# A change to a kernel

A Trainium2 kernel in raw Bass. Each change is traced through the code before it is run; then its result is given, and at the end why.

## The inputs

From the reference program:

~~~python
kernel_name = 'mk_decoder_postln_d1_seqx_r8_10f5de'
~~~

The reference program's inputs, by name, type and shape:

~~~text
x: float32 [16, 128, 128]
ctx_1024: float32 [16, 77, 128]
L0_attn_W1: float32 [128, 128]
L0_attn_W2: float32 [128, 128]
L0_attn_W3: float32 [128, 128]
L0_attn_Wo: float32 [128, 128]
L0_xattn_Wq: float32 [128, 128]
L0_ffn_gate_w: float32 [128, 8]
L0_ffn_w1s: float32 [8, 128, 512]
L0_ffn_w2s: float32 [8, 512, 128]
L0_ffn_w3s: float32 [8, 128, 512]
~~~

## The kernel

This version passes the check below. Parts that the changes do not touch are left out, as marked.

~~~python
from contextlib import ExitStack
import numpy as np
import concourse.bass as bass
from concourse import mybir
F32 = mybir.dt.float32
BF16, F16 = mybir.dt.bfloat16, mybir.dt.float16
I32, U32 = mybir.dt.int32, mybir.dt.uint32
ALU = mybir.AluOpType
ACT = mybir.ActivationFunctionType
AXIS_X = mybir.AxisListType.X
B, S, E = 16, 128, 128
H, D = 8, 16
TL = S // H
L = 77
NE, I = 8, 512
C = I // 128
PAIRS = B // 2
EPS = 1e-5
EITHER_AT = 8
MASKED = -1e30
HEAD_SCALE, CROSS_SCALE = float(H) ** -0.5, float(E) ** -0.5
ROWS = B * S
SLOTS = 2 * ROWS // 128 + NE - 1
EXPERT_TILES = ROWS // 128
Y_ROWS = 2 * ROWS + SLOTS * 128
RING = 4
RUNS = (SLOTS - RING - 1) // RING
LAST_FROM = RING * (RUNS + 1)
COLUMNS = {"cos": TL, "sin": TL, "ident": 128, "before": 128, "same_before": 128, "same": NE, "lower": NE * NE,
           "tile_rows": EXPERT_TILES, "iota": 128, "token": B, "spare": SLOTS}
CONST_COLS = sum(COLUMNS.values())
def shape_constants():
# ... lines 33 to 35 left out
    parts = {
        "cos": cos, "sin": sin, "ident": row == col,
        "before": row < col,
        "same_before": (row // NE < col // NE) & (row % NE == col % NE),
        "same": row % NE == e[None, :],
        "lower": np.tile((e[None, :] < e[:, None]).reshape(1, -1), (128, 1)),
        "tile_rows": np.tile(128 * np.arange(EXPERT_TILES)[None, :], (128, 1)),
        "iota": np.tile(col, (128, 1)),
# ... lines 44 to 47 left out
def rope_tables():
    inv = (1.0 / np.float32(10000.0) ** (np.arange(0, D, 2, dtype=np.float32) / np.float32(D))).astype(np.float32)
    pos = (np.arange(TL)[None, :] * H + np.arange(H)[:, None]).astype(np.float32)
    ang = pos[:, None, :] * np.repeat(inv, 2)[None, :, None]
    ang = ang.astype(np.float32).reshape(H * D, TL)
    return np.cos(ang), np.sin(ang)
def build(nc, x, ctx_in, w_q, w_k, w_v, w_o, w_x, gate_w, w1s, w2s, w3s, consts, out):
    with ExitStack() as ctx:
        def sb(name, shape, dt=F32):
            return ctx.enter_context(nc.sbuf_tensor(name, shape, dt))
        def sem(name):
            return ctx.enter_context(nc.semaphore(name))
        def two(make, name, *a):
            return [make(f"{name}{n}", *a) for n in range(2)]
        def ring(make, name, *a):
            return [make(f"{name}{n}", *a) for n in range(RING)]
        qk_dram = nc.dram_tensor("qk_dram", (2, H, D, 2 * 2 * S), F32, kind="Internal").ap()
        v_dram = nc.dram_tensor("v_dram", (2, 2, S, E), F32, kind="Internal").ap()
        y_dram = nc.dram_tensor("y_dram", (Y_ROWS, E), F32, kind="Internal").ap()
        x2_dram = nc.dram_tensor("x2_dram", (B, S, E), F32, kind="Internal").ap()
        const = sb("const", [128, CONST_COLS])
        table, at = {}, 0
        for name, width in COLUMNS.items():
            table[name] = const[:, at:at + width]
            at += width
        rope_cos, rope_sin, ident = table["cos"], table["sin"], table["ident"]
        ident16 = sb("ident16", [128, 128], BF16)
        mask16 = sb("mask16", [128, 2, L], BF16)
        exponent = sb("exponent", [128, 2])
        w_nat = sb("w_nat", [128, 5, 128])
        w_proj = sb("w_proj", [128, 5, 128])
        wo_rows = sb("wo_rows", [128, H, TL])
        wo_t = sb("wo_t", [128, 128])
        wx_t = sb("wx_t", [128, 128])
        wx_gram = sb("wx_gram", [128, 128])
        gate = sb("gate", [128, NE])
        c_rows = two(sb, "c_rows", [L, 4, 128])
        c_t = two(sb, "c_t", [128, 4 * L])
        xk_all = sb("xk_all", [L, B, 128])
        xkk_all = sb("xkk_all", [128, B * L])
        x_all = sb("x_all", [128, B, 128])
        xs = two(sb, "xs", [128, 2, 128])
        x_t = two(sb, "x_t", [128, 256])
        cos_part = two(sb, "cos_part", [128, 512])
        sin_part = two(sb, "sin_part", [128, 512])
        qk_sb = two(sb, "qk_sb", [128, 512])
        qk_t = two(sb, "qk_t", [32 + D, H, 2, S])
        q_t = two(sb, "q_t", [32 + D, H, H, TL])
        v_sb = two(sb, "v_sb", [128, 2, 128])
        v_h = two(sb, "v_h", [128, 2, H, 2 * D])
        top, less_top = two(sb, "top", [128, 4]), two(sb, "less_top", [128, 4])
        e_sb = two(sb, "e_sb", [128, 4, 128])
# ... lines 100 to 121 left out
        either = sb("either", [128, B, NE])
# ... lines 123 to 136 left out
        from_now, to_now = ring(sb, "from_now", [128, 1], U32), two(sb, "to_now", [128, 1], U32)
        w1_sb, w3_sb = sb("w1_sb", [128, NE, I]), sb("w3_sb", [128, NE, I])
        w2_sb = sb("w2_sb", [128, NE, C, 128])
        xg = ring(sb, "xg", [128, 128])
        xg_t = two(sb, "xg_t", [128, 128])
# ... lines 142 to 151 left out
        bank = [ctx.enter_context(nc.psum_tensor(f"bank{n}", [128, 512], F32)) for n in range(8)]
        SCORE = bank[0:2]
        TURN = bank[2:4]
        PROJ, PROJ_ROT, MIX, OUTS = bank[4:8]
        MIX_A, MIX_B = MIX[:, 0:256], MIX[:, 256:512]
        AV = OUTS[:, 0:128]
        AV_T = [PROJ[:, 256:512], PROJ_ROT[:, 256:512]]
        Y = [PROJ[:, 0:128], PROJ_ROT[:, 0:128]]
        LOGITS = PROJ[:, 128:128 + 2 * NE]
        TOTAL, PLACE, COUNT, TABLE = bank[0][:, 0:128], bank[1][:, 0:128], bank[2][:, 0:NE], bank[3][:, 0:2 * SLOTS]
        HID1, HID3, INNER_T, XG_T, Y_SLOT = bank[0:2], bank[2:4], bank[4:6], bank[6][:, 0:128], bank[7][:, 0:128]
        var1_made, var2_made = sem("var1_made"), sem("var2_made")
        const_in, w_in, gate_in = sem("const_in"), sem("w_in"), sem("gate_in")
        consts_made, ones_made, wo_ordered = sem("consts_made"), sem("ones_made"), sem("wo_ordered")
        w_turned, w_copied = sem("w_turned"), sem("w_copied")
        c_in = two(sem, "c_in")
        c_turned, c_copied, c_made, c_kept = sem("c_turned"), sem("c_copied"), sem("c_made"), sem("c_kept")
        x_all_in, x_in = sem("x_all_in"), two(sem, "x_in")
        xt_ps, xt_sb = sem("xt_ps"), sem("xt_sb")
        qk_ps, v_ps, rope_parts, roped, v_rows = sem("qk_ps"), sem("v_ps"), sem("rope_parts"), sem("roped"), sem("v_rows")
        qk_stored, qk_placed, q_ordered = two(sem, "qk_stored"), two(sem, "qk_placed"), sem("q_ordered")
        v_stored, v_placed = two(sem, "v_stored"), two(sem, "v_placed")
        score_ps, top_found, bias_made, exped = sem("score_ps"), sem("top_found"), sem("bias_made"), sem("exped")
        et_ps, et_sb, av_ps, rcp_made, o_made = sem("et_ps"), sem("et_sb"), sem("av_ps"), sem("rcp_made"), sem("o_made")
        av_copied, avt_ps = sem("av_copied"), sem("avt_ps")
        y_ps, y_added, stats1_made, mv1_made, rstd1_made, x1_made = (
            sem("y_ps"), sem("y_added"), sem("stats1_made"), sem("mv1_made"), sem("rstd1_made"), sem("x1_made"))
        x1t_ps, x1t_sb, xscore_ps, xtop_found, xbias_made = sem("x1t_ps"), sem("x1t_sb"), sem("xscore_ps"), sem("xtop_found"), sem("xbias_made")
        xexped, xet_ps, xet_sb, xo_ps, xsum_step = sem("xexped"), sem("xet_ps"), sem("xet_sb"), sem("xo_ps"), sem("xsum_step")
        res2_made, stats2_made, mv2_made, rstd2_made, x2_made = (
# ... lines 182 to 185 left out
        hot_made, hot_used, table_ps, lists_made, ones_set = sem("hot_made"), sem("hot_used"), sem("table_ps"), sem("lists_made"), sem("ones_set")
        experts_in, from_copied, to_copied = sem("experts_in"), sem("from_copied"), sem("to_copied")
        gathered, scattered = ring(sem, "gathered"), two(sem, "scattered")
        xgt_ps, xgt_sb, hid1_ps, hid3_ps, gated_made, inner_made = (
            sem("xgt_ps"), sem("xgt_sb"), sem("hid1_ps"), sem("hid3_ps"), sem("gated_made"), sem("inner_made"))
        innert_ps, innert_sb, yslot_ps, yslot_sb = sem("innert_ps"), sem("innert_sb"), sem("yslot_ps"), sem("yslot_sb")
        rows_in = two(sem, "rows_in")
        weighed, res3_made, stats3_made, mv3_made, pool_step3, rstd3_made, out_made = (
            sem("weighed"), sem("res3_made"), sem("stats3_made"), sem("mv3_made"), sem("pool_step3"), sem("rstd3_made"), sem("out_made"))
        out_stored = two(sem, "out_stored")
        waits_met = {e.engine: sem(f"waits_met_{n}") for n, e in enumerate((nc.sync, nc.vector, nc.gpsimd))}
        def wait_alone(engine, semaphore, value):
            engine.wait_ge(semaphore, value)
            engine.sem_inc(waits_met[engine.engine], 1)
        block = ctx.enter_context(nc.Block())
        @block.sync
        def _(sp):
            sp.dma_start(const[:, :], consts).then_inc(const_in, 16)
            for n, w in enumerate((w_q, w_k, w_v, w_o, w_x)):
                sp.dma_start(w_nat[:, n, :], w).then_inc(w_in, 16)
            def load_context(u, slot):
                sp.dma_start(c_rows[slot][:, :, :], ctx_in[bass.ds(4 * u, 4)].rearrange("b l e -> l b e")).then_inc(c_in[slot], 16)
            def load_x_all():
                sp.dma_start(x_all[:, :, :], x.rearrange("b t e -> t b e")).then_inc(x_all_in, 16)
            def load_x(n, slot):
                sp.dma_start(xs[slot][:, :, :], x[bass.ds(2 * n, 2)].rearrange("b t e -> t b e")).then_inc(x_in[slot], 16)
            load_context(0, 0)
            load_x(0, 0)
            load_context(1, 1)
            sp.dma_start(gate[:, :], gate_w).then_inc(gate_in, 16)
            load_x(1, 1)
            load_x_all()
            for u in range(2, 4):
                sp.wait_ge(c_turned, u - 1)
                load_context(u, u % 2)
            def rearrange(n, slot, k):
                wait_alone(sp, roped, n + 1)
                if k >= 1:
                    wait_alone(sp, qk_placed[slot], 32 * k)
                sp.dma_start(qk_dram[slot].rearrange("j d t -> (j d) t"), qk_sb[slot][:, :]).then_inc(qk_stored[slot], 16)
                wait_alone(sp, v_rows, n + 1)
                if k >= 1:
                    wait_alone(sp, v_placed[slot], 16 * H * k)
                sp.dma_start(v_dram[slot].rearrange("b t c -> t b c"), v_sb[slot][:, :, :]).then_inc(v_stored[slot], 16)
                wait_alone(sp, qk_stored[slot], 16 * k + 16)
                if k >= 1:
                    wait_alone(sp, score_ps, 4 * (n - 1))
                else:
                    wait_alone(sp, ones_made, 4)
                for b in range(2):
                    sp.dma_start(qk_t[slot][32 * b:32 * b + D, :, :, :].rearrange("d j w t -> d j (w t)"),
                                 qk_dram[slot][:, :, b * 256:(b + 1) * 256].rearrange("j d t -> d j t")).then_inc(qk_placed[slot], 16)
                wait_alone(sp, v_stored[slot], 16 * k + 16)
                if k >= 1:
                    wait_alone(sp, av_ps, 4 * (n - 1))
                for j in range(H):
                    sp.dma_start(v_h[slot][j * TL:(j + 1) * TL, :, :, 0:D],
                                 v_dram[slot][:, :, j * D:(j + 1) * D].rearrange("b (h t) d -> t b h d", h=H)).then_inc(v_placed[slot], 16)
            def store_x2(u, slot):
                wait_alone(sp, x2_made, 2 * u + 2)
                sp.dma_start(x2_dram[bass.ds(2 * u, 2)].rearrange("b t e -> t b e"), x2[slot][:, :, :]).then_inc(x2_stored[slot], 16)
            rearrange(0, 0, 0)
            sp.dma_start(w1_sb[:, :, :], w1s.rearrange("e h i -> h e i")).then_inc(experts_in, 16)
            sp.dma_start(w3_sb[:, :, :], w3s.rearrange("e h i -> h e i")).then_inc(experts_in, 16)
            sp.dma_start(w2_sb[:, :, :, :], w2s.rearrange("e (c p) h -> p e c h", c=C)).then_inc(experts_in, 16)
            def pair(u, slot, k, age, has_next, has_after):
                if has_after:
                    wait_alone(sp, xt_ps, u + 1)
                    load_x(u + 2, slot)
                if has_next:
                    rearrange(u + 1, 1 - slot, k + slot)
                if age >= 2:
                    store_x2(u - 2, slot)
            pair(0, 0, 0, 0, True, True)
            pair(1, 1, 0, 1, True, True)
            with sp.Fori(0, 2) as i:
                pair(2 * i + 2, 0, i + 1, 2, True, True)
                pair(2 * i + 3, 1, i + 1, 3, True, True)
            pair(6, 0, 3, 6, True, False)
            pair(7, 1, 3, 7, False, False)
            store_x2(6, 0)
            store_x2(7, 1)
            sp.wait_ge(x2_stored[0], 16 * 4)
            sp.wait_ge(x2_stored[1], 16 * 4)
            def load_rows(u, slot, k):
                if k is not None:
                    wait_alone(sp, res3_made, 2 * (u - 1))
                for choice in range(2):
                    sp.dma_start(y_rows[slot][:, choice, :, :], y_dram[bass.ds(2 * S * u + choice * ROWS, 2 * S), :].rearrange("(b t) e -> t b e", b=2))\
                      .then_inc(rows_in[slot], 16)
                sp.dma_start(x2_rows[slot][:, :, :], x2_dram[bass.ds(2 * u, 2)].rearrange("b t e -> t b e")).then_inc(rows_in[slot], 16)
            def store_rows(u, slot):
                wait_alone(sp, out_made, 2 * u + 2)
                sp.dma_start(out[bass.ds(2 * u, 2)].rearrange("b t e -> t b e"), out_rows[slot][:, :, :]).then_inc(out_stored[slot], 16)
            sp.wait_ge(scattered[0], 16 * ((SLOTS + 1) // 2))
            sp.wait_ge(scattered[1], 16 * (SLOTS // 2))
# ... lines 282 to 288 left out
            store_rows(PAIRS - 1, 1)
            sp.wait_ge(out_stored[0], 16 * PAIRS // 2)
            sp.wait_ge(out_stored[1], 16 * PAIRS // 2)
        @block.tensor
        def _(pe):
            pe.wait_ge(const_in, 16)
            pe.wait_ge(w_in, 80)
            for n in range(3):
                mm = pe.transpose(TURN[0][:, n * 128:(n + 1) * 128], w_nat[:, n, :], ident)
            pe.wait_ge(wo_ordered, 1)
            pe.transpose(TURN[1][:, 0:128], wo_rows[:, :, :].rearrange("e j t -> e (j t)"), ident)
            pe.transpose(TURN[1][:, 128:256], w_nat[:, 4, :], ident)
            pe.matmul(TURN[1][:, 256:384], w_nat[:, 4, :], w_nat[:, 4, :], start=True, stop=True).then_inc(w_turned, 1)
            pe.wait_ge(w_copied, 2)
            def context(u, slot, m):
                pe.wait_ge(c_in[slot], 16 * m + 16)
                for b in range(4):
                    mm = pe.transpose(SCORE[slot][:, b * L:(b + 1) * L], c_rows[slot][:, b, :], ident[0:L, 0:L])
                mm.then_inc(c_turned, 1)
                pe.wait_ge(c_copied, u + 1)
                if u >= 1:
                    pe.wait_ge(c_kept, 2 * u)
                for b in range(4):
                    pe.matmul(TURN[0][0:L, b * 128:(b + 1) * 128], c_t[slot][:, b * L:(b + 1) * L], wx_t[:, :], start=True, stop=True)
                pe.matmul(TURN[1][:, 0:4 * L], wx_gram[:, :], c_t[slot][:, :], start=True, stop=True).then_inc(c_made, 1)
            for u in range(4):
                context(u, u % 2, u // 2)
            pe.wait_ge(c_kept, 8)
            def turn_x(n, slot, k, first):
                if first:
                    if n >= 1:
                        pe.wait_ge(v_rows, n)
                else:
                    pe.wait_ge(res2_made, 2 * (n - 2))
                pe.wait_ge(x_in[slot], 16 * k + 16)
                for b in range(2):
                    mm = pe.transpose(MIX_A[:, b * 128:(b + 1) * 128], xs[slot][:, b, :], ident)
                mm.then_inc(xt_ps, 1)
            def project(n, slot, rotated, age):
                pe.wait_ge(xt_sb, n + 1)
                if age >= 1:
                    pe.wait_ge(y_added, 2 * (n - 1) - 1 + rotated)
                bank = (PROJ, PROJ_ROT)[rotated]
                pe.matmul(bank[:, 0:256], w_proj[:, rotated, :], x_t[slot][:, :], start=True, stop=True)
                pe.matmul(bank[:, 256:512], w_proj[:, 2 + rotated, :], x_t[slot][:, :], start=True, stop=True).then_inc(qk_ps, 1)
            def project_v(n, slot):
                pe.wait_ge(xt_sb, n + 1)
                for b in range(2):
                    mm = pe.matmul(MIX_B[:, b * 128:(b + 1) * 128], x_t[slot][:, b * 128:(b + 1) * 128], w_proj[:, 4, :], start=True, stop=True)
                mm.then_inc(v_ps, 1)
            def scores(u, slot, k, g, first):
                G = 4 * u + g
# ... lines 341 to 345 left out
                for h in range(4):
                    head, rows = (g % 2) * 4 + h, slice(32 * (g // 2), 32 * (g // 2) + D)
                    mm = pe.matmul(SCORE[g % 2][:, h * 128:(h + 1) * 128], q_t[slot][rows, head, :, :].rearrange("d j t -> d (j t)"),
                                   qk_t[slot][rows, :, 1, head * TL:(head + 1) * TL], start=True, stop=True)
                mm.then_inc(score_ps, 1)
            def turn_e(u, g, first):
                G = 4 * u + g
                pe.wait_ge(exped, G + 1)
                if not (first and g < 2):
                    pe.wait_ge(et_sb, G - 1)
                for h in range(4):
                    mm = pe.transpose(TURN[g % 2][:, h * 128:(h + 1) * 128], e_sb[g % 2][:, h, :], ident)
                mm.then_inc(et_ps, 1)
            def times_v(u, slot, k, g, first):
                G, b = 4 * u + g, g // 2
                if g == 0:
                    pe.wait_ge(v_placed[slot], 16 * H * (k + 1))
                pe.wait_ge(et_sb, G + 1)
                if not (first and g == 0):
                    pe.wait_ge(av_copied, G)
                for h in range(4):
                    mm = pe.matmul(AV[32 * h:32 * (h + 1), :], v_h[slot][:, b, (g % 2) * 4 + h, :], e_t[g % 2][:, h, :], start=True, stop=True)
                mm.then_inc(av_ps, 1)
            def turn_av(u, g, projected=None, last=False):
                G = 4 * u + g
                if g == 0:
                    pe.wait_ge(rope_parts, 2 * projected)
                    if last:
                        pe.wait_ge(y_added, 2 * u)
                pe.wait_ge(av_copied, G + 1)
                pe.transpose(AV_T[g // 2][:, 128 * (g % 2):128 * (g % 2 + 1)], av_sb[g % 2][:, :], ident).then_inc(avt_ps, 1)
            def mix_rows(u, b):
                pe.wait_ge(o_made, 2 * u + b + 1)
                pe.matmul(Y[b], wo_t[:, :], o_sb[b][:, :], start=True, stop=True).then_inc(y_ps, 1)
            def cross_turn(u, slot, rows_of_v, turned):
                pe.wait_ge(v_rows, rows_of_v)
                if turned is not None:
                    pe.wait_ge(x2t_sb, turned)
                pe.wait_ge(x1_made, 2 * u + 2)
                for b in range(2):
                    mm = pe.transpose(MIX_A[:, b * 128:(b + 1) * 128], x1[slot][:, b, :], ident)
                mm.then_inc(x1t_ps, 1)
            def cross_scores(u):
                pe.wait_ge(x1t_sb, u + 1)
                for b in range(2):
                    to = MIX_B[:, b * L:(b + 1) * L]
                    pe.matmul(to, x1_t[:, b * 128:(b + 1) * 128], xkk_all[:, bass.ds((2 * u + b) * L, L)], start=True, stop=False)
                    mm = pe.matmul(to, ident16[:, :], mask16[:, b, :], start=False, stop=True)
                mm.then_inc(xscore_ps, 1)
            def cross_turn_e(u):
                pe.wait_ge(xexped, u + 1)
                for b in range(2):
                    mm = pe.transpose(MIX_A[0:L, b * 128:(b + 1) * 128], xe_sb[:, b, :], ident)
                mm.then_inc(xet_ps, 1)
            def cross_times_v(u):
                pe.wait_ge(xet_sb, u + 1)
                for b in range(2):
                    mm = pe.matmul(MIX_B[:, b * 128:(b + 1) * 128], xe_t[:, b * 128:(b + 1) * 128],
                                   xk_all[:, bass.ds(2 * u + b, 1), :].rearrange("l b e -> l (b e)"), start=True, stop=True)
                mm.then_inc(xo_ps, 1)
            def turn_x2(u, slot, rows_of_v, last=False):
                pe.wait_ge(v_rows, rows_of_v)
                if last:
                    pe.wait_ge(res2_made, 2 * u + 2)
                pe.wait_ge(x2_made, 2 * u + 2)
                for b in range(2):
                    mm = pe.transpose(MIX_A[:, b * 128:(b + 1) * 128], x2[slot][:, b, :], ident)
                mm.then_inc(x2t_ps, 1)
            def route(u):
                pe.wait_ge(x2t_sb, u + 1)
                for b in range(2):
                    mm = pe.matmul(LOGITS[:, b * NE:(b + 1) * NE], x2_t[:, b * 128:(b + 1) * 128], gate[:, :], start=True, stop=True)
                mm.then_inc(logit_ps, 1)
            turn_x(0, 0, 0, True)
            project(0, 0, 0, 0)
            project(0, 0, 1, 0)
            project_v(0, 0)
            pe.wait_ge(gate_in, 16)
            def pair(u, slot, k, age, has_next):
                first = age == 0
                scores(u, slot, k, 0, first)
                if age >= 1:
                    turn_av(u - 1, 3)
                if has_next:
                    turn_x(u + 1, 1 - slot, k + slot, age < 2)
                scores(u, slot, k, 1, first)
                if has_next:
                    project(u + 1, 1 - slot, 0, age)
                if age >= 1:
                    mix_rows(u - 1, 1)
                if has_next:
                    project_v(u + 1, 1 - slot)
                    project(u + 1, 1 - slot, 1, age)
                turn_e(u, 0, first)
                scores(u, slot, k, 2, first)
                turn_e(u, 1, first)
                if age >= 2:
                    turn_x2(u - 2, slot, u + 2 if has_next else u + 1, not has_next)
                scores(u, slot, k, 3, first)
                times_v(u, slot, k, 0, first)
                if age >= 1:
                    cross_turn(u - 1, 1 - slot, u + 2 if has_next else u + 1, None if age < 2 else u - 1)
                turn_e(u, 2, first)
                if age >= 1:
                    cross_scores(u - 1)
                turn_av(u, 0, u + 2 if has_next else u + 1, not has_next)
                times_v(u, slot, k, 1, first)
                turn_e(u, 3, first)
                if age >= 1:
                    cross_turn_e(u - 1)
                if age >= 2:
                    route(u - 2)
                turn_av(u, 1)
                times_v(u, slot, k, 2, first)
                if age >= 1:
                    cross_times_v(u - 1)
                mix_rows(u, 0)
                turn_av(u, 2)
                times_v(u, slot, k, 3, first)
# ... lines 465 to 498 left out
            def turn_rows(s, ring, k):
                pe.wait_ge(gathered[ring], 16 * k + 16)
                pe.transpose(XG_T, xg[ring][:, :], ident).then_inc(xgt_ps, 1)
            def hidden(s, slot, expert, to, w_sb, done):
                mm = pe.matmul(to[slot][:, :], xg_t[slot][:, :], w_sb[:, bass.ds(expert, 1), :].rearrange("h a i -> h (a i)"), start=True, stop=True)
                mm.then_inc(done, 1)
            def down(s, slot, expert, first):
                pe.wait_ge(innert_sb, s + 1)
                if not first:
                    pe.wait_ge(yslot_sb, s)
                for c in range(C):
                    mm = pe.matmul(Y_SLOT, inner_t[slot][:, c, :], w2_sb[:, bass.ds(expert, 1), c, :].rearrange("i a h -> i (a h)"),
                                   start=(c == 0), stop=(c == C - 1))
                mm.then_inc(yslot_ps, 1)
            def turn_inner(s, slot):
                pe.wait_ge(inner_made, s + 1)
                for c in range(C):
                    mm = pe.transpose(INNER_T[slot][:, c * 128:(c + 1) * 128], inner[slot][:, c * 128:(c + 1) * 128], ident)
                mm.then_inc(innert_ps, 1)
            def tile(s, ring, k, age, expert, expert_before, has_next):
                slot = ring % 2
                pe.wait_ge(xgt_sb, s + 1)
                hidden(s, slot, expert, HID1, w1_sb, hid1_ps)
                hidden(s, slot, expert, HID3, w3_sb, hid3_ps)
                if has_next:
                    turn_rows(s + 1, (ring + 1) % RING, k + (ring + 1) // RING)
                if age >= 2:
                    down(s - 2, slot, expert_before, age < 3)
                if age >= 1:
                    turn_inner(s - 1, 1 - slot)
            def tiles_from(s, k, count, age, before, last=False):
                experts = list(before)
                for n in range(count):
                    experts.append(pe.value_load(expert_of[0:1, bass.ds(s + n, 1)], min_val=0, max_val=NE - 1))
                    tile(s + n, n, k, min(age + n, RING), experts[-1], experts[-3], not (last and n == count - 1))
                return experts[-2:]
            pe.wait_ge(lists_made, 1)
            pe.wait_ge(experts_in, 48)
            turn_rows(0, 0, 0)
            held = [pe.alloc_register(f"expert_before{n}") for n in range(2)]
            def hold(experts):
                for register, expert in zip(held, experts):
                    pe.reg_mov(register, expert)
            def experts_held():
                return [pe.snap(bass.RuntimeValue.of_register_unchecked(r)).with_bounds(min_val=0, max_val=NE - 1) for r in held]
            hold(tiles_from(0, 0, RING, 0, [None, None]))
            with pe.Fori(0, RUNS) as i:
                hold(tiles_from(RING * i + RING, i + 1, RING, RING, experts_held()))
            experts = tiles_from(LAST_FROM, RUNS + 1, SLOTS - LAST_FROM, RING, experts_held(), True)
            down(SLOTS - 2, (SLOTS - 2) % 2, experts[0], False)
            turn_inner(SLOTS - 1, (SLOTS - 1) % 2)
            down(SLOTS - 1, (SLOTS - 1) % 2, experts[1], False)
        @block.scalar
        def _(act):
            act.wait_ge(w_turned, 1)
            act.copy(wo_t[:, :], TURN[1][:, 0:128])
            act.copy(wx_t[:, :], TURN[1][:, 128:256])
            act.copy(wx_gram[:, :], TURN[1][:, 256:384]).then_inc(w_copied, 1)
            def context(u, slot):
                act.wait_ge(c_turned, u + 1)
                act.copy(c_t[slot][:, :], SCORE[slot][:, 0:4 * L]).then_inc(c_copied, 1)
                act.wait_ge(c_made, u + 1)
                act.copy(xk_all[:, bass.ds(4 * u, 4), :], TURN[0][0:L, :].rearrange("l (b e) -> l b e", b=4)).then_inc(c_kept, 1)
            for u in range(4):
                context(u, u % 2)
            def copy_x_t(n, slot):
                act.wait_ge(xt_ps, n + 1)
                act.copy(x_t[slot][:, :], MIX_A).then_inc(xt_sb, 1)
            def copy_v(n, slot, k):
                act.wait_ge(v_ps, n + 1)
                if k is not None:
                    act.wait_ge(v_stored[slot], 16 * k)
                act.copy(v_sb[slot][:, :, :], MIX_B.rearrange("t (b c) -> t b c", b=2)).then_inc(v_rows, 1)
            def exp(u, g, first):
                G = 4 * u + g
                act.wait_ge(bias_made, G + 1)
                if not (first and g < 2):
                    act.wait_ge(et_ps, G - 1)
                for h in range(4):
                    last = act.activation(e_sb[g % 2][:, h, :], SCORE[g % 2][:, h * 128:(h + 1) * 128], ACT.Exp,
                                          bias=less_top[g % 2][:, h:h + 1], scale=HEAD_SCALE)
                last.then_inc(exped, 1)
            def copy_e_t(u, g, first):
                G = 4 * u + g
                act.wait_ge(et_ps, G + 1)
                if not (first and g < 2):
                    act.wait_ge(av_ps, G - 1)
                act.copy(e_t[g % 2][:, :, :], TURN[g % 2][:, :].rearrange("k (h q) -> k h q", h=4)).then_inc(et_sb, 1)
            def cross_copy_x1(u):
                act.wait_ge(x1t_ps, u + 1)
                act.copy(x1_t[:, :], MIX_A).then_inc(x1t_sb, 1)
            def cross_exp(u):
                act.wait_ge(xbias_made, u + 1)
                for b in range(2):
                    last = act.activation(xe_sb[:, b, :], MIX_B[:, b * L:(b + 1) * L], ACT.Exp, bias=xless_top[:, b:b + 1], scale=CROSS_SCALE)
                last.then_inc(xexped, 1)
            def cross_copy_e(u):
                act.wait_ge(xet_ps, u + 1)
                act.copy(xe_t[:, :], MIX_A[0:L, :]).then_inc(xet_sb, 1)
            def copy_x2_t(u):
                act.wait_ge(x2t_ps, u + 1)
                act.copy(x2_t[:, :], MIX_A).then_inc(x2t_sb, 1)
            def order_q(n, slot, k):
                act.wait_ge(qk_placed[slot], 32 * k + 32)
                act.copy(q_t[slot][:, :, :, :], qk_t[slot][:, :, 0, :].rearrange("d j (h t) -> d h j t", h=H)).then_inc(q_ordered, 1)
            copy_x_t(0, 0)
            copy_v(0, 0, None)
            order_q(0, 0, 0)
            def copy_av(u, g, first):
                G = 4 * u + g
                act.wait_ge(av_ps, G + 1)
                if not (first and g < 2):
                    act.wait_ge(avt_ps, G - 1)
                act.copy(av_sb[g % 2][:, :], AV).then_inc(av_copied, 1)
            def pair(u, slot, k, age, has_next):
                first = age == 0
                if has_next:
                    copy_x_t(u + 1, 1 - slot)
                exp(u, 0, first)
                exp(u, 1, first)
                if has_next:
                    copy_v(u + 1, 1 - slot, None if first else k + slot)
                copy_e_t(u, 0, first)
                copy_e_t(u, 1, first)
                if age >= 2:
                    copy_x2_t(u - 2)
                exp(u, 2, first)
                copy_av(u, 0, first)
                if age >= 1:
                    cross_copy_x1(u - 1)
                exp(u, 3, first)
                copy_e_t(u, 2, first)
                if age >= 1:
                    cross_exp(u - 1)
                copy_av(u, 1, first)
                copy_e_t(u, 3, first)
                if age >= 1:
                    cross_copy_e(u - 1)
                copy_av(u, 2, first)
                if has_next:
                    order_q(u + 1, 1 - slot, k + slot)
                copy_av(u, 3, first)
# ... lines 641 to 656 left out
            def copy_rows(s, slot):
                act.wait_ge(xgt_ps, s + 1)
                act.copy(xg_t[slot][:, :], XG_T).then_inc(xgt_sb, 1)
            def copy_inner(s, slot, age):
                act.wait_ge(innert_ps, s + 1)
                if age >= 2:
                    act.wait_ge(yslot_ps, s - 1)
                act.copy(inner_t[slot][:, :, :], INNER_T[slot][:, :].rearrange("i (c t) -> i c t", c=C)).then_inc(innert_sb, 1)
            def tile(s, slot, age, has_next):
                act.wait_ge(hid1_ps, s + 1)
                if age >= 2:
                    act.wait_ge(inner_made, s - 1)
                act.activation(gated[slot][:, :], HID1[slot][:, :], ACT.Silu).then_inc(gated_made, 1)
                if has_next:
                    copy_rows(s + 1, 1 - slot)
                if age >= 1:
                    copy_inner(s - 1, 1 - slot, age - 1)
# ... lines 674 to 681 left out
            def normalise3(u, slot, stored):
                act.wait_ge(rstd3_made, u + 1)
                if stored is not None:
                    act.wait_ge(out_stored[slot], stored)
                for b in range(2):
                    act.activation(out_rows[slot][:, b, :], res3[slot][:, b, :], ACT.Identity, bias=shift3[slot][:, b:b + 1],
                                   scale=rstd3[slot][:, b:b + 1]).then_inc(out_made, 1)
# ... lines 689 to 692 left out
                    normalise3(2 * i + 2 + slot, slot, 16 * (i + 1))
        @block.vector
        def _(dve):
            dve.wait_ge(w_in, 80)
            dve.tensor_copy(wo_rows[:, :, :], w_nat[:, 3, :].rearrange("e (t j) -> e j t", j=H)).then_inc(wo_ordered, 1)
            dve.wait_ge(w_turned, 1)
            for w, n in ((0, 0), (2, 1), (4, 2)):
                dve.tensor_copy(w_proj[:, w, :], TURN[0][:, n * 128:(n + 1) * 128])
            for w, n in ((1, 0), (3, 1)):
                pairs_of = w_proj[:, w, :].rearrange("e (i two) -> e i two", two=2)
                turned = TURN[0][:, n * 128:(n + 1) * 128].rearrange("e (i two) -> e i two", two=2)
                dve.tensor_scalar(pairs_of[:, :, 0:1], turned[:, :, 1:2], -1.0, None, ALU.mult)
                last = dve.tensor_copy(pairs_of[:, :, 1:2], turned[:, :, 0:1])
            last.then_inc(w_copied, 1)
            for slot in range(2):
                dve.memset(v_h[slot][:, :, :, D + 1:], 0.0)
                dve.memset(v_h[slot][:, :, :, D:D + 1], 1.0).then_inc(ones_made, 1)
                dve.memset(qk_t[slot][:, :, :, :], 0.0).then_inc(ones_made, 1)
            for u in range(4):
                dve.wait_ge(c_made, u + 1)
                dve.tensor_copy(xkk_all[:, 4 * L * u:4 * L * (u + 1)], TURN[1][:, 0:4 * L]).then_inc(c_kept, 1)
            def rope(n, slot, k):
                for m, (part, ps, table) in enumerate(((cos_part, PROJ, rope_cos), (sin_part, PROJ_ROT, rope_sin))):
                    dve.wait_ge(qk_ps, 2 * n + 1 + m)
                    dve.tensor_tensor(part[slot][:, :].rearrange("c (h t) -> c h t", t=TL), ps[:, :].rearrange("c (h t) -> c h t", t=TL),
                                      table.rearrange("c (o t) -> c o t", o=1).to_broadcast([128, 512 // TL, TL]), ALU.mult).then_inc(rope_parts, 1)
                dve.wait_ge(rope_parts, 2 * n + 2)
                if k is not None:
                    dve.wait_ge(qk_stored[slot], 16 * k)
                total, cos, sin = [p[slot][:, :] for p in (qk_sb, cos_part, sin_part)]
                dve.tensor_tensor(total.rearrange("c (b w t) -> c w b t", b=2, w=2), cos.rearrange("c (w b t) -> c w b t", b=2, w=2),
                                  sin.rearrange("c (w b t) -> c w b t", b=2, w=2), ALU.add).then_inc(roped, 1)
            def maximum(u, g, first):
                G = 4 * u + g
                s = SCORE[g % 2][:, :].rearrange("q (h k) -> q h k", h=4)
                dve.wait_ge(score_ps, G + 1)
                dve.tensor_reduce(top[g % 2][:, :], s, AXIS_X, ALU.max).then_inc(top_found, 1)
                dve.wait_ge(top_found, G + 1)
                dve.tensor_scalar(less_top[g % 2][:, :], top[g % 2][:, :], -HEAD_SCALE, None, ALU.mult).then_inc(bias_made, 1)
            def keep_logits(u):
                dve.wait_ge(logit_ps, u + 1)
                dve.tensor_copy(logits[:, bass.ds(2 * u, 2), :], LOGITS.rearrange("t (b e) -> t b e", b=2)).then_inc(logit_sb, 1)
            def normalise_heads(u, b, first, routed=None):
                N = 2 * u + b
# ... lines 737 to 746 left out
            def norm1(u, slot, b, first):
                N = 2 * u + b
                dve.wait_ge(y_ps, N + 1)
                dve.tensor_tensor(res1[:, b, :], Y[b], x_all[:, bass.ds(N, 1), :].rearrange("t b e -> t (b e)"), ALU.add).then_inc(y_added, 1)
                dve.wait_ge(y_added, N + 1)
                dve.bn_stats(stats1[:, b, :], res1[:, b, :]).then_inc(stats1_made, 1)
# ... lines 753 to 756 left out
            def apply1(u, slot, b, first):
                dve.wait_ge(rstd1_made, 2 * u + b + 1)
                if not first:
                    dve.wait_ge(x1t_ps, u - 1)
                dve.tensor_scalar(x1[slot][:, b, :], res1[:, b, :], mv1[:, b, 0:1], rstd1[:, b:b + 1], ALU.subtract, ALU.mult).then_inc(x1_made, 1)
            def cross_maximum(u, first):
                s = MIX_B[:, 0:2 * L].rearrange("q (b k) -> q b k", b=2)
                dve.wait_ge(xscore_ps, u + 1)
                dve.tensor_reduce(xtop[:, :], s, AXIS_X, ALU.max).then_inc(xtop_found, 1)
                dve.wait_ge(xtop_found, u + 1)
                dve.tensor_scalar(xless_top[:, :], xtop[:, :], -CROSS_SCALE, None, ALU.mult).then_inc(xbias_made, 1)
            def cross_sum(u):
                dve.wait_ge(xexped, u + 1)
                dve.tensor_reduce(xsum[:, :], xe_sb[:, :, :], AXIS_X, ALU.add).then_inc(xsum_step, 1)
                dve.wait_ge(xsum_step, 2 * u + 1)
                dve.reciprocal(xrcp[:, :], xsum[:, :]).then_inc(xsum_step, 1)
# ... lines 773 to 781 left out
                    dve.bn_stats(stats2[:, b, :], res2[:, b, :]).then_inc(stats2_made, 1)
                for b in range(2):
                    wait_alone(dve, stats2_made, 2 * u + b + 1)
                    dve.bn_aggr(mv2[:, b, :], stats2[:, b, :]).then_inc(mv2_made, 1)
                dve.wait_ge(mv2_made, 2 * u + 2)
                dve.tensor_scalar(var2[:, :].rearrange("t (b o) -> t b o", o=1), mv2[:, :, 1:2], EPS, None, ALU.add).then_inc(var2_made, 1)
            def apply2(u, slot, k, first):
                dve.wait_ge(rstd2_made, u + 1)
                if not first:
                    dve.wait_ge(x2_stored[slot], 16 * k)
                    dve.wait_ge(x2t_ps, u - 1)
                for b in range(2):
                    dve.tensor_scalar(x2[slot][:, b, :], res2[:, b, :], mv2[:, b, 0:1], rstd2[:, b:b + 1], ALU.subtract, ALU.mult).then_inc(x2_made, 1)
            rope(0, 0, None)
            dve.wait_ge(x_all_in, 16)
            def pair(u, slot, k, age, has_next):
                first = age == 0
                maximum(u, 0, first)
                if age >= 1:
                    normalise_heads(u - 1, 1, age < 2)
                maximum(u, 1, first)
                if age >= 1:
                    norm1(u - 1, 1 - slot, 1, age < 2)
                if has_next:
                    rope(u + 1, 1 - slot, k + slot if age >= 1 else None)
                if age >= 2:
                    apply2(u - 2, slot, k - 1, age < 4)
                maximum(u, 2, first)
                if age >= 1:
                    apply1(u - 1, 1 - slot, 0, age < 3)
                    apply1(u - 1, 1 - slot, 1, age < 3)
                maximum(u, 3, first)
                if age >= 1:
                    cross_maximum(u - 1, False)
                    cross_sum(u - 1)
                normalise_heads(u, 0, first, u - 2 if age >= 2 else None)
                if age >= 1:
                    norm2(u - 1, 1 - slot)
                norm1(u, slot, 0, first)
# ... lines 821 to 839 left out
            def step(instruction):
                instruction.then_inc(route_step, 1)
            def spread(a, shape):
                return a.to_broadcast(shape)
# ... lines 844 to 922 left out
            dve.wait_ge(route_step, 38)
            step(dve.tensor_scalar(expert_of[:, :], expert_f[:, :], float(NE - 1), None, ALU.min))
            dve.wait_ge(hot_used, 2 * B)
            step(dve.tensor_copy(taken[:, :, :], TABLE.rearrange("p (c s) -> p c s", c=2)))
# ... lines 927 to 940 left out
            def product_of(s, slot, age):
                dve.wait_ge(hid3_ps, s + 1)
                dve.wait_ge(gated_made, s + 1)
                if age >= 2:
                    dve.wait_ge(innert_ps, s - 1)
                dve.tensor_tensor(inner[slot][:, :], gated[slot][:, :], HID3[slot][:, :], ALU.mult).then_inc(inner_made, 1)
            def keep_y(s, slot, k):
                dve.wait_ge(yslot_ps, s + 1)
                if k is not None:
                    dve.wait_ge(scattered[slot], 16 * k)
                dve.tensor_copy(y_sb[slot][:, :], Y_SLOT).then_inc(yslot_sb, 1)
            def tile(s, slot, k, age):
                product_of(s, slot, age)
                if age >= 2:
                    keep_y(s - 2, slot, None if age < 4 else k - 1)
# ... lines 956 to 963 left out
            def add_rows(u, slot, k, age):
                dve.wait_ge(rows_in[slot], 48 * (k + 1))
                if age >= 2:
                    dve.wait_ge(out_made, 2 * (u - 1))
                for b in range(2):
                    for c, before in ((0, x2_rows), (1, res3)):
                        if c == 1:
                            dve.wait_ge(weighed, 2 * u + b + 1)
                        dve.scalar_tensor_tensor(out=res3[slot][:, b, :], in0=y_rows[slot][:, c, b, :], scalar=share[:, c, bass.ds(2 * u + b, 1)],
                                                 in1=before[slot][:, b, :], op0=ALU.mult, op1=ALU.add).then_inc((weighed, res3_made)[c], 1)
                for b in range(2):
                    dve.wait_ge(res3_made, 2 * u + b + 1)
                    dve.bn_stats(stats3[slot][:, b, :], res3[slot][:, b, :]).then_inc(stats3_made, 1)
                for b in range(2):
                    wait_alone(dve, stats3_made, 2 * u + b + 1)
                    dve.bn_aggr(mv3[slot][:, b, :], stats3[slot][:, b, :]).then_inc(mv3_made, 1)
            add_rows(0, 0, 0, 0)
            add_rows(1, 1, 0, 1)
            with dve.Fori(0, PAIRS // 2 - 1) as i:
                add_rows(2 * i + 2, 0, i + 1, 2)
                add_rows(2 * i + 3, 1, i + 1, 3)
        @block.gpsimd
        def _(pool):
            pool.memset(mask16[:, :, :], 0.0).then_inc(consts_made, 1)
            pool.wait_ge(consts_made, 1)
            pool.affine_select(out=mask16[:, :, :], in_=mask16[:, :, :], compare_op=ALU.is_ge, fill=MASKED, base=0,
                               pattern=[[0, 2], [-1, L]], channel_multiplier=1).then_inc(consts_made, 1)
            pool.memset(exponent[:, :], -0.5).then_inc(consts_made, 1)
            pool.wait_ge(consts_made, 3)
            pool.wait_ge(const_in, 16)
            pool.tensor_copy(ident16[:, :], ident).then_inc(consts_made, 1)
            def root1(u, b):
                pool.wait_ge(var1_made, 2 * u + b + 1)
                pool.tensor_tensor(rstd1[:, b:b + 1], var1[:, b:b + 1], exponent[:, 0:1], ALU.pow).then_inc(rstd1_made, 1)
            def root2(u):
                pool.wait_ge(var2_made, u + 1)
                pool.tensor_tensor(rstd2[:, :], var2[:, :], exponent[:, :], ALU.pow).then_inc(rstd2_made, 1)
            def pair(u, slot, k, age, has_next):
                if age >= 1:
                    root1(u - 1, 1)
                if age >= 1:
                    root2(u - 1)
                root1(u, 0)
# ... lines 1007 to 1013 left out
            def gather(s, at, age):
                if age >= RING:
                    pool.wait_ge(xgt_ps, s - RING + 1)
                pool.tensor_copy(from_now[at][:, :], from_row[:, bass.ds(s, 1)]).then_inc(from_copied, 1)
                wait_alone(pool, from_copied, s + 1)
                pool.indirect_dma_start(out=xg[at][:, :], out_offset=None, in_=x2_dram.rearrange("b t e -> (b t) e"),
                                        in_offset=bass.IndirectOffsetOnAxis(ap=from_now[at][:, :], axis=0)).then_inc(gathered[at], 16)
            def scatter(s, slot):
                pool.wait_ge(yslot_sb, s + 1)
                pool.tensor_copy(to_now[slot][:, :], to_row[:, bass.ds(s, 1)]).then_inc(to_copied, 1)
                wait_alone(pool, to_copied, s + 1)
                pool.indirect_dma_start(out=y_dram, out_offset=bass.IndirectOffsetOnAxis(ap=to_now[slot][:, :], axis=0),
                                        in_=y_sb[slot][:, :], in_offset=None).then_inc(scattered[slot], 16)
            pool.wait_ge(lists_made, 1)
# ... lines 1028 to 1055 left out
_INS = ["x", "ctx_1024", "L0_attn_W1", "L0_attn_W2", "L0_attn_W3", "L0_attn_Wo", "L0_xattn_Wq",
        "L0_ffn_gate_w", "L0_ffn_w1s", "L0_ffn_w2s", "L0_ffn_w3s"]
def kernel(**inputs):
# ... lines 1059 to 1062 left out
    for name in _INS + ["shape_constants"]:
        a = shape_constants() if name == "shape_constants" else np.ascontiguousarray(inputs[name])
        arrays[f"in_{name}"] = a
        args.append(nc.dram_tensor(f"in_{name}", a.shape, mybir.dt.from_np(a.dtype), kind="ExternalInput").ap())
    args.append(nc.dram_tensor("out", (B, S, E), F32, kind="ExternalOutput").ap())
# ... lines 1068 to 1071 left out
~~~

## The check

Each version is built for the chip and then run in the instruction-level simulator with its race detector on. The run must end, and the outputs must be finite and agree with the reference within bounds. A version can fail by a data race, a semaphore race, a deadlock, NaN or inf, wrong values, a read of memory that it has not written, or a refusal by the build. The simulator fills memory that was never written with NaN and refuses most reads of bytes that still belong to an earlier tile. The race detector takes semaphore waits and drains, with what follows from them, as order. Queue order serves between TensorE's matmuls and transposes, except in the row-tile case below; on another engine it does not order a compute instruction's write after an earlier compute instruction's read, whatever the distance. It also counts as data races, when nothing orders them, two engines on one PSUM bank and 32-partition quadrant, reads included; two matmuls from different row tiles of one tiling mode into one bank and quadrant; and two Pool instructions in which different Q7 cores both read or both write the same 16 partitions, the cores being counted from each operand's start partition. A wait on an engine's compute instruction covers its earlier compute instructions. Most reads of SBUF or PSUM bytes last written under another tensor's name are refused, padding included.

## Change 1, to the kernel above

~~~diff
--- before.py
+++ after.py
@@ -81,7 +81,7 @@
         wx_t = sb("wx_t", [128, 128])
         wx_gram = sb("wx_gram", [128, 128])
         gate = sb("gate", [128, NE])
-        c_rows = two(sb, "c_rows", [L, 4, 128])
+        c_rows = sb("c_rows", [L, B, 128])
         c_t = two(sb, "c_t", [128, 4 * L])
         xk_all = sb("xk_all", [L, B, 128])
         xkk_all = sb("xkk_all", [128, B * L])
@@ -164,7 +164,7 @@
         const_in, w_in, gate_in = sem("const_in"), sem("w_in"), sem("gate_in")
         consts_made, ones_made, wo_ordered = sem("consts_made"), sem("ones_made"), sem("wo_ordered")
         w_turned, w_copied = sem("w_turned"), sem("w_copied")
-        c_in = two(sem, "c_in")
+        c_in = sem("c_in")
         c_turned, c_copied, c_made, c_kept = sem("c_turned"), sem("c_copied"), sem("c_made"), sem("c_kept")
         x_all_in, x_in = sem("x_all_in"), two(sem, "x_in")
         xt_ps, xt_sb = sem("xt_ps"), sem("xt_sb")
@@ -203,21 +203,20 @@
             sp.dma_start(const[:, :], consts).then_inc(const_in, 16)
             for n, w in enumerate((w_q, w_k, w_v, w_o, w_x)):
                 sp.dma_start(w_nat[:, n, :], w).then_inc(w_in, 16)
-            def load_context(u, slot):
-                sp.dma_start(c_rows[slot][:, :, :], ctx_in[bass.ds(4 * u, 4)].rearrange("b l e -> l b e")).then_inc(c_in[slot], 16)
             def load_x_all():
                 sp.dma_start(x_all[:, :, :], x.rearrange("b t e -> t b e")).then_inc(x_all_in, 16)
             def load_x(n, slot):
                 sp.dma_start(xs[slot][:, :, :], x[bass.ds(2 * n, 2)].rearrange("b t e -> t b e")).then_inc(x_in[slot], 16)
-            load_context(0, 0)
             load_x(0, 0)
-            load_context(1, 1)
-            sp.dma_start(gate[:, :], gate_w).then_inc(gate_in, 16)
+            for rows in (slice(0, 4), slice(4, B)):
+                sp.dma_start(c_rows[:, rows, :], ctx_in[rows].rearrange("b l e -> l b e")).then_inc(c_in, 16)
             load_x(1, 1)
             load_x_all()
-            for u in range(2, 4):
-                sp.wait_ge(c_turned, u - 1)
-                load_context(u, u % 2)
+            sp.dma_start(gate[:, :], gate_w).then_inc(gate_in, 16)
+            def load_expert(e):
+                for to, w in ((w1_sb, w1s), (w3_sb, w3s)):
+                    sp.dma_start(to[:, bass.ds(e, 1), :], w[bass.ds(e, 1)].rearrange("e h i -> h e i")).then_inc(experts_in, 16)
+                sp.dma_start(w2_sb[:, bass.ds(e, 1), :, :], w2s[bass.ds(e, 1)].rearrange("e (c p) h -> p e c h", c=C)).then_inc(experts_in, 16)
             def rearrange(n, slot, k):
                 wait_alone(sp, roped, n + 1)
                 if k >= 1:
@@ -245,9 +244,6 @@
                 wait_alone(sp, x2_made, 2 * u + 2)
                 sp.dma_start(x2_dram[bass.ds(2 * u, 2)].rearrange("b t e -> t b e"), x2[slot][:, :, :]).then_inc(x2_stored[slot], 16)
             rearrange(0, 0, 0)
-            sp.dma_start(w1_sb[:, :, :], w1s.rearrange("e h i -> h e i")).then_inc(experts_in, 16)
-            sp.dma_start(w3_sb[:, :, :], w3s.rearrange("e h i -> h e i")).then_inc(experts_in, 16)
-            sp.dma_start(w2_sb[:, :, :, :], w2s.rearrange("e (c p) h -> p e c h", c=C)).then_inc(experts_in, 16)
             def pair(u, slot, k, age, has_next, has_after):
                 if has_after:
                     wait_alone(sp, xt_ps, u + 1)
@@ -256,6 +252,7 @@
                     rearrange(u + 1, 1 - slot, k + slot)
                 if age >= 2:
                     store_x2(u - 2, slot)
+                load_expert(u)
             pair(0, 0, 0, 0, True, True)
             pair(1, 1, 0, 1, True, True)
             with sp.Fori(0, 2) as i:
@@ -300,10 +297,10 @@
             pe.transpose(TURN[1][:, 128:256], w_nat[:, 4, :], ident)
             pe.matmul(TURN[1][:, 256:384], w_nat[:, 4, :], w_nat[:, 4, :], start=True, stop=True).then_inc(w_turned, 1)
             pe.wait_ge(w_copied, 2)
-            def context(u, slot, m):
-                pe.wait_ge(c_in[slot], 16 * m + 16)
+            def context(u, slot):
+                pe.wait_ge(c_in, 16 * min(u + 1, 2))
                 for b in range(4):
-                    mm = pe.transpose(SCORE[slot][:, b * L:(b + 1) * L], c_rows[slot][:, b, :], ident[0:L, 0:L])
+                    mm = pe.transpose(SCORE[slot][:, b * L:(b + 1) * L], c_rows[:, 4 * u + b, :], ident[0:L, 0:L])
                 mm.then_inc(c_turned, 1)
                 pe.wait_ge(c_copied, u + 1)
                 if u >= 1:
@@ -311,9 +308,6 @@
                 for b in range(4):
                     pe.matmul(TURN[0][0:L, b * 128:(b + 1) * 128], c_t[slot][:, b * L:(b + 1) * L], wx_t[:, :], start=True, stop=True)
                 pe.matmul(TURN[1][:, 0:4 * L], wx_gram[:, :], c_t[slot][:, :], start=True, stop=True).then_inc(c_made, 1)
-            for u in range(4):
-                context(u, u % 2, u // 2)
-            pe.wait_ge(c_kept, 8)
             def turn_x(n, slot, k, first):
                 if first:
                     if n >= 1:
@@ -420,6 +414,9 @@
             project(0, 0, 0, 0)
             project(0, 0, 1, 0)
             project_v(0, 0)
+            for u in range(4):
+                context(u, u % 2)
+            pe.wait_ge(c_kept, 8)
             pe.wait_ge(gate_in, 16)
             def pair(u, slot, k, age, has_next):
                 first = age == 0
@@ -533,7 +530,7 @@
                     tile(s + n, n, k, min(age + n, RING), experts[-1], experts[-3], not (last and n == count - 1))
                 return experts[-2:]
             pe.wait_ge(lists_made, 1)
-            pe.wait_ge(experts_in, 48)
+            pe.wait_ge(experts_in, 16 * 3 * NE)
             turn_rows(0, 0, 0)
             held = [pe.alloc_register(f"expert_before{n}") for n in range(2)]
             def hold(experts):
@@ -559,8 +556,6 @@
                 act.copy(c_t[slot][:, :], SCORE[slot][:, 0:4 * L]).then_inc(c_copied, 1)
                 act.wait_ge(c_made, u + 1)
                 act.copy(xk_all[:, bass.ds(4 * u, 4), :], TURN[0][0:L, :].rearrange("l (b e) -> l b e", b=4)).then_inc(c_kept, 1)
-            for u in range(4):
-                context(u, u % 2)
             def copy_x_t(n, slot):
                 act.wait_ge(xt_ps, n + 1)
                 act.copy(x_t[slot][:, :], MIX_A).then_inc(xt_sb, 1)
@@ -603,6 +598,8 @@
                 act.copy(q_t[slot][:, :, :, :], qk_t[slot][:, :, 0, :].rearrange("d j (h t) -> d h j t", h=H)).then_inc(q_ordered, 1)
             copy_x_t(0, 0)
             copy_v(0, 0, None)
+            for u in range(4):
+                context(u, u % 2)
             order_q(0, 0, 0)
             def copy_av(u, g, first):
                 G = 4 * u + g
@@ -704,13 +701,6 @@
                 dve.tensor_scalar(pairs_of[:, :, 0:1], turned[:, :, 1:2], -1.0, None, ALU.mult)
                 last = dve.tensor_copy(pairs_of[:, :, 1:2], turned[:, :, 0:1])
             last.then_inc(w_copied, 1)
-            for slot in range(2):
-                dve.memset(v_h[slot][:, :, :, D + 1:], 0.0)
-                dve.memset(v_h[slot][:, :, :, D:D + 1], 1.0).then_inc(ones_made, 1)
-                dve.memset(qk_t[slot][:, :, :, :], 0.0).then_inc(ones_made, 1)
-            for u in range(4):
-                dve.wait_ge(c_made, u + 1)
-                dve.tensor_copy(xkk_all[:, 4 * L * u:4 * L * (u + 1)], TURN[1][:, 0:4 * L]).then_inc(c_kept, 1)
             def rope(n, slot, k):
                 for m, (part, ps, table) in enumerate(((cos_part, PROJ, rope_cos), (sin_part, PROJ_ROT, rope_sin))):
                     dve.wait_ge(qk_ps, 2 * n + 1 + m)
@@ -793,6 +783,9 @@
                 for b in range(2):
                     dve.tensor_scalar(x2[slot][:, b, :], res2[:, b, :], mv2[:, b, 0:1], rstd2[:, b:b + 1], ALU.subtract, ALU.mult).then_inc(x2_made, 1)
             rope(0, 0, None)
+            for u in range(4):
+                dve.wait_ge(c_made, u + 1)
+                dve.tensor_copy(xkk_all[:, 4 * L * u:4 * L * (u + 1)], TURN[1][:, 0:4 * L]).then_inc(c_kept, 1)
             dve.wait_ge(x_all_in, 16)
             def pair(u, slot, k, age, has_next):
                 first = age == 0
@@ -984,6 +977,10 @@
                 add_rows(2 * i + 3, 1, i + 1, 3)
         @block.gpsimd
         def _(pool):
+            for slot in range(2):
+                pool.memset(qk_t[slot][:, :, :, :], 0.0).then_inc(ones_made, 1)
+                pool.memset(v_h[slot][:, :, :, D + 1:], 0.0)
+                pool.memset(v_h[slot][:, :, :, D:D + 1], 1.0).then_inc(ones_made, 1)
             pool.memset(mask16[:, :, :], 0.0).then_inc(consts_made, 1)
             pool.wait_ge(consts_made, 1)
             pool.affine_select(out=mask16[:, :, :], in_=mask16[:, :, :], compare_op=ALU.is_ge, fill=MASKED, base=0,
~~~

### Trace

1. The diff, in order.
   - `c_rows` becomes one `[L, B, 128]` tensor, where it was two of `[L, 4, 128]`.
   - `c_in` becomes one semaphore, where it was two.
   - SP: `load_context` goes. Two DMAs fill `c_rows[:, 0:4, :]` and `c_rows[:, 4:16, :]`, both on `c_in`. The gate load moves later. `load_expert` is added.
   - SP: the three whole expert loads go, and `load_expert(u)` ends each `pair`.
   - PE: `context` waits `c_in` for `16 * min(u + 1, 2)`, reads `c_rows[:, 4 * u + b, :]`, and runs after `project_v(0, 0)`.
   - PE: the `experts_in` wait is now `16 * 3 * NE`.
   - ACT: the `context` loop moves behind `copy_v(0, 0, None)`.
   - DVE: the memsets of `v_h` and `qk_t` leave, and the `xkk_all` copies move behind `rope(0, 0, None)`.
   - Pool: it takes those memsets, with `ones_made`.

2. Space. The old `c_rows` took 2 * 4 * 128 * 4 = 4096 bytes per partition; the new one takes 16 * 128 * 4 = 8192. The growth is 4096 bytes. The total cannot be formed, since many allocations are left out. No finding rests on it.

3. Shapes. `ctx_in[0:4]` rearranged is `[77, 4, 128]`, and `ctx_in[4:16]` is `[77, 12, 128]`; the destinations match. The transposes read indices 4u+b: 0..3 for u = 0, 4..7 for u = 1, 12..15 for u = 3. Together the DMAs write all 16, so no element lacks a writer.

4. Does the PE wait for context 0 name the first DMA? SP runs this loop: `for rows in (slice(0, 4), slice(4, B)):` with `.then_inc(c_in, 16)`. Nothing stands between the two issues. The issue of the second waits neither for the completion of the first nor for any PE progress. When both are in flight, `c_in` can rise from either. PE executes `pe.wait_ge(c_in, 16 * min(u + 1, 2))`, which is 16 at u = 0 and 32 at u = 1, 2, 3.
   - The value 32 is the full total and can only be met by both DMAs.
   - The value 16 is half of it. It can be met by 16 from the first DMA, by 16 from the second, or by a mixture.

5. Could issue order on the SP queue make 16 mean the first DMA? The Trainium skill's page "DMA: Bandwidth & Descriptors" says that completion is not FIFO per issuing engine, and that two DMAs in flight on one semaphore let the later one's early engine completions fill the count for the earlier. By its rule for k, both DMAs have 77 partitions outermost, so k is 11 on HWDGE. The sequencer writes the remaining 5 at once for each, so 10 of the 16 can be present with no data landed, and any 6 engine completions from either DMA supply the rest. PE can then transpose `c_rows[:, 0..3, :]` before it is written.

6. Does another wait cover the first DMA before that read? Ahead of `context(0, 0)` PE waits `const_in`, `w_in`, `wo_ordered`, `w_copied`, `x_in[0]` and `xt_sb`. None is incremented by, or follows from, a context load. Moving `context` behind `project_v` makes it later in time, but adds no edge. The former code had `c_in[0]` and `c_in[1]`, and its second load on each slot stood behind `sp.wait_ge(c_turned, u - 1)`, so each threshold had one source. That separation is gone. This is a semaphore race.

7. Startup cycle, for deadlock.
   - PE: `turn_x(0)` needs `x_in[0]`, and `project` needs `xt_sb` 1.
   - ACT: the weight copies, `copy_x_t(0)`, `copy_v(0)` on `v_ps` 1, then contexts 0..3.
   - DVE: `rope(0)` on `qk_ps` 1 and 2, then `c_made` 1..4.
   - PE's `c_kept` waits are 2, 4, 6 inside the loop and 8 after it. ACT and DVE each add one per context, neither blocked by later PE work.
   
   `order_q(0)` needs SP's `rearrange(0)`, which needs `roped` 1, `v_rows` 1 and `ones_made` 4. None of these waits for ACT's `order_q`. The startup makes progress.

8. PSUM in the moved loop. Contexts write SCORE and TURN; `rope` reads PROJ and PROJ_ROT, `copy_v` reads MIX: different banks. The DVE weight copies out of TURN[0] and ACT's out of TURN[1] close at `pe.wait_ge(w_copied, 2)`. For u ≥ 1 TURN is rewritten after `c_kept` 2u, by which both its readers have finished. SCORE[slot] at u = 2 follows the `c_copied` waits. ACT overwrites `c_t[0]` at u = 2 after `c_made` had reached 1, so the PE readers are done. The first trip of `pair` finds SCORE copied and TURN kept through `c_kept` 8.

9. Memsets on Pool. Each slot gives two increments, so the total is 4, which SP's `wait_alone(sp, ones_made, 4)` takes as a full total before the first `qk_t` and `v_h` DMAs of each slot. The unsignalled `v_h[...D + 1:]` memset precedes a signalled one on the same engine, and a wait on that one covers it. The memsets write disjoint bytes from partition 0, so each Q7 core keeps its own partitions. ACT and PE reach the bytes through `qk_placed` and `v_placed`, behind SP's wait.

10. Experts. `pair` runs for u = 0, 1, then 2..5 in the two-trip loop, then 6 and 7: eight experts, three DMAs each, 24 * 16 = 384. PE waits `16 * 3 * NE` = 384, the full total, so unordered completions do no harm here. The destinations are disjoint slices. In the middle trip i = 0 loads experts 2 and 3. The gate load keeps its `gate_in` wait at 16.

11. The left-out lines of `scores`, `normalise_heads`, `norm1` and `norm2` stay unseen; the finding does not depend on them.

12. Weighing. Every place but one closes. The `c_in` ≥ 16 wait at u = 0 can be met by increments of either of two unordered DMAs, on every schedule, since both are issued with no guard. The resulting early read of `c_rows` would be a data race or unwritten memory, but it is a consequence of the ambiguous wait, met first at the semaphore. The forecast is a semaphore race on `c_in`.

Verdict before the run: it fails with a semaphore race (chance of passing: 6 in 100).

### Result

The version failed with a semaphore race.

~~~text
SemaphoreRace: PE (I-493) waits for semaphore $110 c_in >= 16, which can be met by SP (I-59) (incremented it to 16) and also by SP (I-60) (incremented it to 32): on hardware the wait may pass after either.
~~~

## Trying a fix

Steps 4 and 5 found it: PE's I-493 is the context wait at u = 0, with threshold 16, while SP's I-59 and I-60 are the two `c_rows` loads that share `$110 c_in`. Each load needs its own semaphore, so the early four-row start survives.

~~~diff
--- before.py
+++ after.py
@@ -165,5 +165,5 @@
         consts_made, ones_made, wo_ordered = sem("consts_made"), sem("ones_made"), sem("wo_ordered")
         w_turned, w_copied = sem("w_turned"), sem("w_copied")
-        c_in = sem("c_in")
+        c_in = two(sem, "c_in")
         c_turned, c_copied, c_made, c_kept = sem("c_turned"), sem("c_copied"), sem("c_made"), sem("c_kept")
         x_all_in, x_in = sem("x_all_in"), two(sem, "x_in")
@@ -209,6 +209,6 @@
                 sp.dma_start(xs[slot][:, :, :], x[bass.ds(2 * n, 2)].rearrange("b t e -> t b e")).then_inc(x_in[slot], 16)
             load_x(0, 0)
-            for rows in (slice(0, 4), slice(4, B)):
-                sp.dma_start(c_rows[:, rows, :], ctx_in[rows].rearrange("b l e -> l b e")).then_inc(c_in, 16)
+            for n, rows in enumerate((slice(0, 4), slice(4, B))):
+                sp.dma_start(c_rows[:, rows, :], ctx_in[rows].rearrange("b l e -> l b e")).then_inc(c_in[n], 16)
             load_x(1, 1)
             load_x_all()
@@ -299,5 +299,5 @@
             pe.wait_ge(w_copied, 2)
             def context(u, slot):
-                pe.wait_ge(c_in, 16 * min(u + 1, 2))
+                pe.wait_ge(c_in[min(u, 1)], 16)
                 for b in range(4):
                     mm = pe.transpose(SCORE[slot][:, b * L:(b + 1) * L], c_rows[:, 4 * u + b, :], ident[0:L, 0:L])
~~~

Each `c_in` semaphore now gets one increment of 16, so context 0 waits for indices 0..3 and contexts 1..3 for indices 4..15. The semaphore count returns to that of the passing kernel, and no new wait can close a cycle. `experts_in` is awaited only at its full 384. The remaining risk is a fault the first one hid: the moved memsets or the moved contexts. The printed orders around them hold, so a pass is likely. Chance of passing: 87 in 100.

The patched version passed the check.

The run confirms that with one semaphore per context load the startup order, the memsets on Pool and the loads per expert pass together; none was tested alone, and the patched version was not run on a chip. The patch cures the fault. It adds no wait and keeps context 0 free of the second load, at the cost of one more semaphore. The printed lines show no other place to mend.

## Why change 1 failed

The rule that decides the case: a wait must be met only by the increments it is meant to follow. Before the change each slot had its own semaphore, and its second load stood behind `sp.wait_ge(c_turned, u - 1)`, so every threshold had one source.

A chip would be exposed too: the Trainium skill's page "DMA: Bandwidth & Descriptors" says that completion is not FIFO per issuing engine, and that stale reads were observed on trn2 when DMAs in flight shared one semaphore. PE could then transpose `c_rows[:, 0:4, :]` before it lands (not run).

The trace in hindsight. The forecast before the first run was right. Steps 4 and 5 decided it, and both hold; step 6 adds that no other PE wait covers the load. The pass of the patched version, which keeps the moved `context` loops, the Pool memsets and the per-expert loads, settles in the simulator the startup order and the expert total. It settles nothing about the chip. Step 11 set the left-out lines aside, and the finding did not need them.

To carry over. When a change merges per-buffer DMA semaphores into one, or removes the wait between two DMAs that share a semaphore, check every wait below the full total of the DMAs that may be in flight: if another unordered DMA can fill that count, the wait names neither of them.
